# Emission and scheduling of the software-pipelined parts at the end of `adaln_block`

A Trainium2 kernel in Tile, reviewed for correctness before it was run.

## The reference

~~~python
import numpy as np
import jax
import jax.numpy as jnp
def _softmax(x, axis=-1):
    return jax.nn.softmax(x, axis=axis)
def _gelu(x):
    return jax.nn.gelu(x, approximate=True)
def _silu(x):
    return jax.nn.silu(x)
def _sigmoid(x):
    return jax.nn.sigmoid(x)
def _layernorm(x, axis=-1, eps=1e-05):
    m = jnp.mean(x, axis=axis, keepdims=True)
    v = jnp.var(x, axis=axis, keepdims=True)
    return (x - m) / jnp.sqrt(v + eps)
def _scatter_add(tgt, idx, src, axis=0):
    return tgt.at[idx].add(src)
def _segment_sum(src, seg, n):
    return jax.ops.segment_sum(src, seg, n)
kernel_name = 'mk_adaln_d1_jaxref_r8_81eb31'
def setup_inputs(seed: int=0):
    np.random.seed(seed)
    _w = jnp.asarray
    def _L0_attn_setup():
        import jax, jax.numpy as jnp
        import numpy as np
        NUM_HEADS = 4
        CHUNK = 64
        GATE_NORM = 16.0
        EPS = 1e-05
        def _xavier(key, fan_in, fan_out):
            gain = 2.0 ** (-2.5)
            limit = gain * np.sqrt(6.0 / (fan_in + fan_out))
            return jax.random.uniform(key, (fan_in, fan_out), jnp.float32, -limit, limit)
        def _to_chunks(t, B, H, NC, C):
            d = t.shape[-1]
            return t.reshape(B, H, NC, C, d).transpose(2, 0, 1, 3, 4)
        def _gla_forward(x, Wq, Wk, Wv, Wg, gk_w1, gk_w2, gk_b2, g_norm_w, Wo):
            B, L, D = x.shape
            H = NUM_HEADS
            C = CHUNK
            NC = L // C
            q = x @ Wq
            k = x @ Wk
            v = x @ Wv
            gk = jax.nn.log_sigmoid(x @ gk_w1 @ gk_w2 + gk_b2) / GATE_NORM
            def split_heads(t):
                return t.reshape(B, L, H, -1).transpose(0, 2, 1, 3)
            q, k, v, gk = map(split_heads, (q, k, v, gk))
            dk = q.shape[-1]
            scale = dk ** (-0.5)
            qc = _to_chunks(q, B, H, NC, C)
            kc = _to_chunks(k, B, H, NC, C)
            vc = _to_chunks(v, B, H, NC, C)
            gc = _to_chunks(gk, B, H, NC, C)
            Bcum = jnp.cumsum(gc, axis=3)
            causal = jnp.tril(jnp.ones((C, C), jnp.float32))
            def step(Hst, inp):
                qi, ki, vi, bi = inp
                qg = qi * jnp.exp(bi) * scale
                kg = ki * jnp.exp(-bi)
                o_inter = jnp.einsum('bhcd,bhde->bhce', qg, Hst)
                A = jnp.einsum('bhtd,bhsd->bhts', qg, kg) * causal
                o_intra = jnp.einsum('bhts,bhse->bhte', A, vi)
                b_last = bi[:, :, -1:, :]
                kH = ki * jnp.exp(b_last - bi)
                H_new = jnp.exp(b_last).transpose(0, 1, 3, 2) * Hst + jnp.einsum('bhcd,bhce->bhde', kH, vi)
                return (H_new, o_inter + o_intra)
            dv = v.shape[-1]
            H0 = jnp.zeros((B, H, dk, dv), jnp.float32)
            _, oc = jax.lax.scan(step, H0, (qc, kc, vc, Bcum))
            o = oc.transpose(1, 2, 0, 3, 4).reshape(B, H, L, dv)
            o = o.transpose(0, 2, 1, 3)
            rms = jnp.sqrt(jnp.mean(o * o, axis=-1, keepdims=True) + EPS)
            o_n = o / rms * g_norm_w
            g = (x @ Wg).reshape(B, L, H, dv)
            o = o_n * g * jax.nn.sigmoid(g)
            return o.reshape(B, L, H * dv) @ Wo
        key = jax.random.key(seed)
        ks = jax.random.split(key, 8)
        B, L, D = (4, 256, 128)
        Dk, Dv, R = (128, 256, 16)
        x = jax.random.normal(ks[0], (B, L, D), jnp.float32)
        return {'x': x, 'Wq': _xavier(ks[1], D, Dk), 'Wk': _xavier(ks[2], D, Dk), 'Wv': _xavier(ks[3], D, Dv), 'Wg': _xavier(ks[4], D, Dv), 'gk_w1': _xavier(ks[5], D, R), 'gk_w2': _xavier(ks[6], R, Dk), 'gk_b2': jnp.zeros((Dk,), jnp.float32), 'g_norm_w': jnp.ones((Dv // NUM_HEADS,), jnp.float32), 'Wo': _xavier(ks[7], Dv, D)}
    _L0_attn_in = _L0_attn_setup()
    def _L0_ffn_setup():
        import jax, jax.numpy as jnp
        import numpy as np
        D_MODEL = 128
        N_HEADS = 16
        HEAD_DIM = D_MODEL // N_HEADS
        KV_LATENT = 64
        N_EXPERTS = 4
        D_HIDDEN = 4 * D_MODEL
        B, T = (2, 128)
        def rmsnorm(x, w, eps=1e-06):
            return w * (x * jax.lax.rsqrt(jnp.mean(x * x, axis=-1, keepdims=True) + eps))
        def layernorm(x, g, b, eps=1e-05):
            mu = jnp.mean(x, axis=-1, keepdims=True)
            var = jnp.mean((x - mu) ** 2, axis=-1, keepdims=True)
            return (x - mu) * jax.lax.rsqrt(var + eps) * g + b
        def apply_rope(x):
            t, d = (x.shape[2], x.shape[3])
            half = d // 2
            pos = jnp.arange(t, dtype=x.dtype)[:, None]
            inv_freq = 1.0 / 10000.0 ** (jnp.arange(half, dtype=x.dtype) / half)
            ang = pos * inv_freq[None, :]
            sin, cos = (jnp.sin(ang), jnp.cos(ang))
            x1, x2 = (x[..., :half], x[..., half:])
            return jnp.concatenate([x1 * cos - x2 * sin, x1 * sin + x2 * cos], axis=-1)
        def mla_attention(x, Wq, Wdkv, Wuk, Wuv, Wo, ln_g, ln_b):
            b, t, _ = x.shape
            q = (x @ Wq.T).reshape(b, t, N_HEADS, HEAD_DIM).transpose(0, 2, 1, 3)
            latent = layernorm(x @ Wdkv.T, ln_g, ln_b)
            k = (latent @ Wuk.T).reshape(b, t, N_HEADS, HEAD_DIM).transpose(0, 2, 1, 3)
            v = (latent @ Wuv.T).reshape(b, t, N_HEADS, HEAD_DIM).transpose(0, 2, 1, 3)
            q = apply_rope(q)
            k = apply_rope(k)
            scores = jnp.einsum('bhqd,bhkd->bhqk', q, k) / np.sqrt(HEAD_DIM)
            causal = jnp.tril(jnp.ones((t, t), dtype=bool))
            scores = jnp.where(causal, scores, -jnp.inf)
            attn = jax.nn.softmax(scores, axis=-1)
            out = jnp.einsum('bhqk,bhkd->bhqd', attn, v).transpose(0, 2, 1, 3).reshape(b, t, D_MODEL)
            return out @ Wo.T
        def moe(x, gate_w, gate_b, W1, b1, W2, b2):
            logits = x @ gate_w.T + gate_b
            top = jnp.argmax(logits, axis=-1)
            onehot = jax.nn.one_hot(top, N_EXPERTS, dtype=x.dtype)
            h = jax.nn.relu(jnp.einsum('btd,ehd->bteh', x, W1) + b1)
            y = jnp.einsum('bteh,edh->bted', h, W2) + b2
            return jnp.einsum('bted,bte->btd', y, onehot)
        key = jax.random.key(seed)
        ks = jax.random.split(key, 16)
        s = lambda fan_in: 1.0 / np.sqrt(fan_in)
        return {'x': jax.random.normal(ks[0], (B, T, D_MODEL), jnp.float32), 'norm1_w': jnp.ones((D_MODEL,), jnp.float32), 'norm2_w': jnp.ones((D_MODEL,), jnp.float32), 'Wq': jax.random.normal(ks[1], (D_MODEL, D_MODEL), jnp.float32) * s(D_MODEL), 'Wdkv': jax.random.normal(ks[2], (KV_LATENT, D_MODEL), jnp.float32) * s(D_MODEL), 'Wuk': jax.random.normal(ks[3], (D_MODEL, KV_LATENT), jnp.float32) * s(KV_LATENT), 'Wuv': jax.random.normal(ks[4], (D_MODEL, KV_LATENT), jnp.float32) * s(KV_LATENT), 'Wo': jax.random.normal(ks[5], (D_MODEL, D_MODEL), jnp.float32) * s(D_MODEL), 'ln_g': jnp.ones((KV_LATENT,), jnp.float32), 'ln_b': jnp.zeros((KV_LATENT,), jnp.float32), 'gate_w': jax.random.normal(ks[6], (N_EXPERTS, D_MODEL), jnp.float32) * s(D_MODEL), 'gate_b': jnp.zeros((N_EXPERTS,), jnp.float32), 'W1': jax.random.normal(ks[7], (N_EXPERTS, D_HIDDEN, D_MODEL), jnp.float32) * s(D_MODEL), 'b1': jnp.zeros((N_EXPERTS, D_HIDDEN), jnp.float32), 'W2': jax.random.normal(ks[8], (N_EXPERTS, D_MODEL, D_HIDDEN), jnp.float32) * s(D_HIDDEN), 'b2': jnp.zeros((N_EXPERTS, D_MODEL), jnp.float32)}
    _L0_ffn_in = _L0_ffn_setup()
    _L0_c = _w((lambda *s: np.random.randn(*s).astype(np.float32) * 0.05)(32, 128))
    _L0_wmod = _w((lambda *s: np.random.randn(*s).astype(np.float32) * 0.05)(128, 6 * 128) * 128 ** (-0.5))
    _d = {'L0_attn_x': _L0_attn_in['x'], 'L0_attn_Wq': _L0_attn_in['Wq'], 'L0_attn_Wk': _L0_attn_in['Wk'], 'L0_attn_Wv': _L0_attn_in['Wv'], 'L0_attn_Wg': _L0_attn_in['Wg'], 'L0_attn_gk_w1': _L0_attn_in['gk_w1'], 'L0_attn_gk_w2': _L0_attn_in['gk_w2'], 'L0_attn_gk_b2': _L0_attn_in['gk_b2'], 'L0_attn_g_norm_w': _L0_attn_in['g_norm_w'], 'L0_attn_Wo': _L0_attn_in['Wo'], 'L0_ffn_norm1_w': _L0_ffn_in['norm1_w'], 'L0_ffn_norm2_w': _L0_ffn_in['norm2_w'], 'L0_ffn_Wq': _L0_ffn_in['Wq'], 'L0_ffn_Wdkv': _L0_ffn_in['Wdkv'], 'L0_ffn_Wuk': _L0_ffn_in['Wuk'], 'L0_ffn_Wuv': _L0_ffn_in['Wuv'], 'L0_ffn_Wo': _L0_ffn_in['Wo'], 'L0_ffn_ln_g': _L0_ffn_in['ln_g'], 'L0_ffn_ln_b': _L0_ffn_in['ln_b'], 'L0_ffn_gate_w': _L0_ffn_in['gate_w'], 'L0_ffn_gate_b': _L0_ffn_in['gate_b'], 'L0_ffn_W1': _L0_ffn_in['W1'], 'L0_ffn_b1': _L0_ffn_in['b1'], 'L0_ffn_W2': _L0_ffn_in['W2'], 'L0_ffn_b2': _L0_ffn_in['b2'], 'L0_c': _L0_c, 'L0_wmod': _L0_wmod}
    _x0 = _d['L0_attn_x']
    _d['L0_attn_x'] = jax.random.normal(jax.random.fold_in(jax.random.key(seed), 1), (32, 256, 128), dtype=_x0.dtype)
    del _x0
    return _d
def reference(L0_attn_x, L0_attn_Wq, L0_attn_Wk, L0_attn_Wv, L0_attn_Wg, L0_attn_gk_w1, L0_attn_gk_w2, L0_attn_gk_b2, L0_attn_g_norm_w, L0_attn_Wo, L0_ffn_norm1_w, L0_ffn_norm2_w, L0_ffn_Wq, L0_ffn_Wdkv, L0_ffn_Wuk, L0_ffn_Wuv, L0_ffn_Wo, L0_ffn_ln_g, L0_ffn_ln_b, L0_ffn_gate_w, L0_ffn_gate_b, L0_ffn_W1, L0_ffn_b1, L0_ffn_W2, L0_ffn_b2, L0_c, L0_wmod):
    def _L0_attn_ref(x, Wq, Wk, Wv, Wg, gk_w1, gk_w2, gk_b2, g_norm_w, Wo):
        import jax, jax.numpy as jnp
        import numpy as np
        NUM_HEADS = 4
        CHUNK = 64
        GATE_NORM = 16.0
        EPS = 1e-05
        def _xavier(key, fan_in, fan_out):
            gain = 2.0 ** (-2.5)
            limit = gain * np.sqrt(6.0 / (fan_in + fan_out))
            return jax.random.uniform(key, (fan_in, fan_out), jnp.float32, -limit, limit)
        def _to_chunks(t, B, H, NC, C):
            d = t.shape[-1]
            return t.reshape(B, H, NC, C, d).transpose(2, 0, 1, 3, 4)
        def _gla_forward(x, Wq, Wk, Wv, Wg, gk_w1, gk_w2, gk_b2, g_norm_w, Wo):
            B, L, D = x.shape
            H = NUM_HEADS
            C = CHUNK
            NC = L // C
            q = x @ Wq
            k = x @ Wk
            v = x @ Wv
            gk = jax.nn.log_sigmoid(x @ gk_w1 @ gk_w2 + gk_b2) / GATE_NORM
            def split_heads(t):
                return t.reshape(B, L, H, -1).transpose(0, 2, 1, 3)
            q, k, v, gk = map(split_heads, (q, k, v, gk))
            dk = q.shape[-1]
            scale = dk ** (-0.5)
            qc = _to_chunks(q, B, H, NC, C)
            kc = _to_chunks(k, B, H, NC, C)
            vc = _to_chunks(v, B, H, NC, C)
            gc = _to_chunks(gk, B, H, NC, C)
            Bcum = jnp.cumsum(gc, axis=3)
            causal = jnp.tril(jnp.ones((C, C), jnp.float32))
            def step(Hst, inp):
                qi, ki, vi, bi = inp
                qg = qi * jnp.exp(bi) * scale
                kg = ki * jnp.exp(-bi)
                o_inter = jnp.einsum('bhcd,bhde->bhce', qg, Hst)
                A = jnp.einsum('bhtd,bhsd->bhts', qg, kg) * causal
                o_intra = jnp.einsum('bhts,bhse->bhte', A, vi)
                b_last = bi[:, :, -1:, :]
                kH = ki * jnp.exp(b_last - bi)
                H_new = jnp.exp(b_last).transpose(0, 1, 3, 2) * Hst + jnp.einsum('bhcd,bhce->bhde', kH, vi)
                return (H_new, o_inter + o_intra)
            dv = v.shape[-1]
            H0 = jnp.zeros((B, H, dk, dv), jnp.float32)
            _, oc = jax.lax.scan(step, H0, (qc, kc, vc, Bcum))
            o = oc.transpose(1, 2, 0, 3, 4).reshape(B, H, L, dv)
            o = o.transpose(0, 2, 1, 3)
            rms = jnp.sqrt(jnp.mean(o * o, axis=-1, keepdims=True) + EPS)
            o_n = o / rms * g_norm_w
            g = (x @ Wg).reshape(B, L, H, dv)
            o = o_n * g * jax.nn.sigmoid(g)
            return o.reshape(B, L, H * dv) @ Wo
        return _gla_forward(x, Wq, Wk, Wv, Wg, gk_w1, gk_w2, gk_b2, g_norm_w, Wo)
    def _L0_ffn_ref(x, norm1_w, norm2_w, Wq, Wdkv, Wuk, Wuv, Wo, ln_g, ln_b, gate_w, gate_b, W1, b1, W2, b2):
        import jax, jax.numpy as jnp
        import numpy as np
        D_MODEL = 128
        N_HEADS = 16
        HEAD_DIM = D_MODEL // N_HEADS
        KV_LATENT = 64
        N_EXPERTS = 4
        D_HIDDEN = 4 * D_MODEL
        B, T = (2, 128)
        def rmsnorm(x, w, eps=1e-06):
            return w * (x * jax.lax.rsqrt(jnp.mean(x * x, axis=-1, keepdims=True) + eps))
        def layernorm(x, g, b, eps=1e-05):
            mu = jnp.mean(x, axis=-1, keepdims=True)
            var = jnp.mean((x - mu) ** 2, axis=-1, keepdims=True)
            return (x - mu) * jax.lax.rsqrt(var + eps) * g + b
        def apply_rope(x):
            t, d = (x.shape[2], x.shape[3])
            half = d // 2
            pos = jnp.arange(t, dtype=x.dtype)[:, None]
            inv_freq = 1.0 / 10000.0 ** (jnp.arange(half, dtype=x.dtype) / half)
            ang = pos * inv_freq[None, :]
            sin, cos = (jnp.sin(ang), jnp.cos(ang))
            x1, x2 = (x[..., :half], x[..., half:])
            return jnp.concatenate([x1 * cos - x2 * sin, x1 * sin + x2 * cos], axis=-1)
        def mla_attention(x, Wq, Wdkv, Wuk, Wuv, Wo, ln_g, ln_b):
            b, t, _ = x.shape
            q = (x @ Wq.T).reshape(b, t, N_HEADS, HEAD_DIM).transpose(0, 2, 1, 3)
            latent = layernorm(x @ Wdkv.T, ln_g, ln_b)
            k = (latent @ Wuk.T).reshape(b, t, N_HEADS, HEAD_DIM).transpose(0, 2, 1, 3)
            v = (latent @ Wuv.T).reshape(b, t, N_HEADS, HEAD_DIM).transpose(0, 2, 1, 3)
            q = apply_rope(q)
            k = apply_rope(k)
            scores = jnp.einsum('bhqd,bhkd->bhqk', q, k) / np.sqrt(HEAD_DIM)
            causal = jnp.tril(jnp.ones((t, t), dtype=bool))
            scores = jnp.where(causal, scores, -jnp.inf)
            attn = jax.nn.softmax(scores, axis=-1)
            out = jnp.einsum('bhqk,bhkd->bhqd', attn, v).transpose(0, 2, 1, 3).reshape(b, t, D_MODEL)
            return out @ Wo.T
        def moe(x, gate_w, gate_b, W1, b1, W2, b2):
            logits = x @ gate_w.T + gate_b
            top = jnp.argmax(logits, axis=-1)
            onehot = jax.nn.one_hot(top, N_EXPERTS, dtype=x.dtype)
            h = jax.nn.relu(jnp.einsum('btd,ehd->bteh', x, W1) + b1)
            y = jnp.einsum('bteh,edh->bted', h, W2) + b2
            return jnp.einsum('bted,bte->btd', y, onehot)
        x = x + mla_attention(rmsnorm(x, norm1_w), Wq, Wdkv, Wuk, Wuv, Wo, ln_g, ln_b)
        x = x + moe(rmsnorm(x, norm2_w), gate_w, gate_b, W1, b1, W2, b2)
        return x
    x = L0_attn_x
    mod = (_silu(L0_c) @ L0_wmod).reshape(L0_c.shape[0], 6, 1, -1)
    sa, ca, ga, sb, cb, gb = (mod[:, 0], mod[:, 1], mod[:, 2], mod[:, 3], mod[:, 4], mod[:, 5])
    ga = (2 * (ga >= 0) - 1) * jnp.maximum(jnp.abs(ga), 0.25)
    gb = (2 * (gb >= 0) - 1) * jnp.maximum(jnp.abs(gb), 0.25)
    h = _layernorm(x, axis=-1) * (1 + ca) + sa
    x = x + ga * _L0_attn_ref(h, L0_attn_Wq, L0_attn_Wk, L0_attn_Wv, L0_attn_Wg, L0_attn_gk_w1, L0_attn_gk_w2, L0_attn_gk_b2, L0_attn_g_norm_w, L0_attn_Wo)
    h = _layernorm(x, axis=-1) * (1 + cb) + sb
    x = x + gb * _L0_ffn_ref(h, L0_ffn_norm1_w, L0_ffn_norm2_w, L0_ffn_Wq, L0_ffn_Wdkv, L0_ffn_Wuk, L0_ffn_Wuv, L0_ffn_Wo, L0_ffn_ln_g, L0_ffn_ln_b, L0_ffn_gate_w, L0_ffn_gate_b, L0_ffn_W1, L0_ffn_b1, L0_ffn_W2, L0_ffn_b2)
    return x
_drawn_inputs = setup_inputs
def setup_inputs(seed=0):
    import zlib
    import numpy as np
    out = dict(_drawn_inputs(seed))
    spreads = {'L0_attn_gk_b2': (0.0, 0.8),
     'L0_attn_g_norm_w': (1.0, 0.6),
     'L0_ffn_norm1_w': (1.0, 0.2),
     'L0_ffn_norm2_w': (1.0, 0.2),
     'L0_ffn_ln_g': (1.0, 0.2),
     'L0_ffn_ln_b': (0.0, 0.1),
     'L0_ffn_gate_b': (0.0, 0.1),
     'L0_ffn_b1': (0.0, 0.487),
     'L0_ffn_b2': (0.0, 0.351)}
    factors = {'L0_attn_Wq': 6.52,
     'L0_attn_Wk': 6.079,
     'L0_attn_Wv': 6.638,
     'L0_attn_Wg': 5.908,
     'L0_attn_gk_w1': 8.0,
     'L0_attn_gk_w2': 8.0,
     'L0_attn_Wo': 5.605}
    for name, (base, spread) in spreads.items():
        noise = np.random.default_rng([zlib.crc32(name.encode()), seed]).standard_normal(out[name].shape)
        drawn = base * np.exp(spread * noise) if base else spread * noise
        out[name] = jnp.asarray(drawn.astype(out[name].dtype))
    for name, factor in factors.items():
        out[name] = (out[name] * factor).astype(out[name].dtype)
    return out
~~~

## The kernel before

This version passed the check below.

Parts that the change does not touch are left out, as marked.

~~~python
from contextlib import ExitStack
import concourse.bass as bass
import concourse.tile as tile
from concourse import mybir
from concourse._compat import with_exitstack
F32 = mybir.dt.float32
BF16 = mybir.dt.bfloat16
U32 = mybir.dt.uint32
AF = mybir.ActivationFunctionType
ALU = mybir.AluOpType
AX = mybir.AxisListType
PSUM = bass.MemoryType.PSUM
P = 128
L = 256
GH, GDK, GDV = 4, 32, 64
CH = 64
MID = 64
AH, AD = 16, 8
NE, FF = 4, 512
FC = FF // P
LAT = 64
NEG = -(2.0 ** 120)
T = 2 * L
NT = T // P
N_PARTS = {"gla": 17, "front": 8, "core": 17, "route": 5, "finish": 2}
GROUPS = (4, 4, 4, 3, 1)
GT = max(GROUPS) * NT
NBLK = max(GROUPS) * NT + NE - 1
WROW = FF + FC * P + FC + P
# ... lines 30 to 35 left out
def adaln_block(ctx: ExitStack, tc: tile.TileContext, d, out):
    nc = tc.nc
    x_d = d["x"]
    B = x_d.shape[0]
    NSTEP = B // 2
    const = ctx.enter_context(tc.tile_pool(name="const", bufs=1))
    dram = ctx.enter_context(tc.tile_pool(name="dram", bufs=1, space=bass.MemoryType.DRAM))
    nc.scalar.preload_act_table_set("natural_log_exp_and_others")
    def load(name, shape, eng):
        t = const.tile(list(shape), F32, tag="w_" + name, name="w_" + name)
        eng.dma_start(t, d[name])
        return t
    cs = const.tile([P, 1028], F32, name="w_consts")
# ... lines 49 to 55 left out
    cmask = const.tile([P, P], F32, name="cmask")
    su16 = const.tile([P, P], F32, name="su16")
    lu16 = const.tile([P, P], F32, name="lu16")
    first = const.tile([P, 1], F32, name="first")
    nc.gpsimd.memset(first[0:MID, :], 1.0 / 16.0)
    nc.gpsimd.memset(first[MID:P, :], 0.0)
    nc.vector.tensor_scalar(su16, tri, 0.0, None, ALU.is_ge)
    nc.vector.tensor_sub(su16, su16, ident)
    nc.vector.tensor_scalar(cmask, su16, -1.0, 1.0, ALU.mult, ALU.add)
    nc.vector.tensor_scalar(su16, su16, 1.0 / 16.0, None, ALU.mult)
    nc.vector.tensor_scalar(lu16, cmask, 1.0 / 16.0, first, ALU.mult, ALU.subtract)
    cols = load("cols", [P, 21], nc.scalar)
# ... lines 68 to 70 left out
    ):
        t = const.tile([P, n], F32, name=name)
# ... lines 73 to 89 left out
    f_wo = const.tile([P, 2, P], F32, name="f_wo")
# ... lines 91 to 99 left out
    gbb = const.tile([P, NE], F32, name="gbb")
    nc.scalar.dma_start(gbb, d["gb"].partition_broadcast(P))
    eps5 = const.tile([P, 1], F32, name="eps5")
    nc.gpsimd.memset(eps5, 1e-5)
    eps6 = const.tile([P, 1], F32, name="eps6")
    nc.gpsimd.memset(eps6, 1e-6)
    one = const.tile([P, 1], F32, name="one")
    nc.gpsimd.memset(one, 1.0)
    ones3 = const.tile([3, P], BF16, name="ones3")
    nc.gpsimd.memset(ones3, 1.0)
    gkb3 = const.tile([3, P], BF16, name="gkb3")
    rest = const.tile([1, P], F32, name="rest")
    nc.vector.tensor_copy(rest, gkb)
    for k in range(3):
        part = const.tile([1, P], BF16, name=f"part{k}")
        nc.vector.tensor_copy(part, rest)
        nc.vector.tensor_sub(rest, rest, part)
        nc.sync.dma_start(gkb3[k : k + 1, :], part)
    pri = const.tile([P, NE], F32, name="pri")
    for e in range(NE):
        nc.gpsimd.memset(pri[:, e : e + 1], float(NE - e))
    before = const.tile([P, P], BF16, name="before")
    nc.gpsimd.memset(before, 1.0)
    nc.gpsimd.affine_select(before, before, [[1, P]], ALU.is_gt, 0.0, base=0, channel_multiplier=-1)
    onesb = const.tile([P, P], BF16, name="onesb")
    nc.gpsimd.memset(onesb, 1.0)
    none = const.tile([P, NE], F32, name="none")
    nc.gpsimd.memset(none, 0.0)
    zrow = const.tile([NBLK, P], F32, name="zrow")
    nc.gpsimd.memset(zrow, 0.0)
    identb = const.tile([P, P], BF16, name="identb")
    nc.vector.tensor_copy(identb, ident)
    mask = const.tile([P, P], BF16, name="mask")
    nc.vector.tensor_copy(mask, tri)
    maskT = const.tile([P, P], BF16, name="maskT")
    nc.gpsimd.memset(maskT, 0.0)
    nc.gpsimd.affine_select(maskT, maskT, [[1, P]], ALU.is_ge, NEG, base=0, channel_multiplier=-1)
    selc = const.tile([P, 4], F32, name="selc")
# ... lines 138 to 140 left out
    sel = const.tile([P, 4, P], BF16, name="sel")
    nc.vector.tensor_copy(sel, bc(selc, 2, P))
    nmx = [const.tile([P, 2, 4, 32], BF16, name=f"nmx{b}") for b in range(2)]
# ... lines 144 to 146 left out
    for k in range(2):
        vm = const.tile([P, NT, AH, 32], F32, name=f"vm{k}")
# ... lines 149 to 159 left out
    saT = const.tile([P, B], F32, name="saT")
    caT = const.tile([P, B], F32, name="caT")
    w12 = const.tile([P, P], F32, name="w12")
    mod_d = dram.tile([B, 4 * P], F32, name="mod_d")
    with tc.tile_pool(name="setup", bufs=1) as setup, tc.tile_pool(
        name="setup_ps", bufs=1, space=PSUM
    ) as setup_ps:
        def temp(name, shape):
            return setup.tile(list(shape), F32, tag=name, name=name)
# ... lines 169 to 172 left out
        w12_ps = setup_ps.tile([P, P], F32, name="w12_ps")
# ... lines 174 to 180 left out
        modT_ps = setup_ps.tile([P, 2 * B], F32, name="modT_ps")
# ... lines 182 to 186 left out
        nc.vector.tensor_copy(saT, modT_ps[:, 0:B])
        nc.vector.tensor_scalar(caT, modT_ps[:, B : 2 * B], 1.0, None, ALU.add)
        mod_ps = setup_ps.tile([B, 4 * P], F32, name="mod_ps")
        nc.tensor.matmul(mod_ps, lhsT=scT, rhs=wmod[:, 2 * P : 6 * P], start=True, stop=True)
        mrow = temp("mrow", [B, 4, P])
        for j in (0, 3):
# ... lines 193 to 196 left out
            nc.vector.tensor_scalar(sg, m, 0.0, 2.0, ALU.is_ge, ALU.mult)
            nc.vector.tensor_scalar(sg, sg, -1.0, None, ALU.add)
            nc.vector.scalar_tensor_tensor(mrow[:, j, :], mag, 0.25, sg, ALU.max, ALU.mult)
        nc.vector.tensor_copy(mrow[:, 1, :], mod_ps[:, P : 2 * P])
        nc.vector.tensor_scalar(mrow[:, 2, :], mod_ps[:, 2 * P : 3 * P], 1.0, None, ALU.add)
        nc.sync.dma_start(mod_d, mrow.rearrange("b k f -> b (k f)"))
    wtab = dram.tile([P * NE, WROW], F32, name="wtab")
# ... lines 204 to 210 left out
    io = ctx.enter_context(tc.tile_pool(name="io", bufs=2))
    wk = ctx.enter_context(tc.tile_pool(name="wk", bufs=1))
    pp = ctx.enter_context(tc.tile_pool(name="pp", bufs=5))
    ex = ctx.enter_context(tc.tile_pool(name="ex", bufs=3))
    st = ctx.enter_context(tc.tile_pool(name="st", bufs=4))
    ps_sc = ctx.enter_context(tc.tile_pool(name="ps_sc", bufs=1, space=PSUM))
    ps_ge = ctx.enter_context(tc.tile_pool(name="ps_ge", bufs=4, space=PSUM))
    def ps(name):
        return ps_ge.tile([P, 512], F32, tag="ps", name=name)
    def sc(name):
        return ps_sc.tile([P, 4, 512], F32, tag="sc", name=name)
    def rsqrt(v, n, eps, scale, name):
        r = st.tile([P, n], F32, tag=f"r{n}", name=name)
# ... lines 224 to 226 left out
    def normalise(dst, src, name):
        s6 = st.tile([P, NT, 6], F32, tag="s6", name=f"s6{name}")
        mv = st.tile([P, NT, 2], F32, tag="mv", name=f"mv{name}")
# ... lines 230 to 238 left out
    def rms_normalise(dst, src, name):
        sq = wk.tile([P, NT, P], F32, tag="sq", name=f"sq{name}")
        nc.scalar.activation(sq, src, AF.Square)
        ss = st.tile([P, NT], F32, tag="ss", name=f"ss{name}")
        nc.vector.tensor_reduce(ss, sq, AX.X, ALU.add)
        r = rsqrt(ss, NT, eps6, 1.0 / P, f"rr{name}")
        for i in range(NT):
            nc.vector.tensor_scalar(dst[:, i, :], src[:, i, :], r[:, i : i + 1], None, ALU.mult)
    def transposed(src, name, width=P):
        pt = ps(f"tp{name}")
# ... lines 249 to 252 left out
    def fetch(s):
        xt = io.tile([P, NT, P], F32, tag="x", name=f"x{s}")
# ... lines 255 to 259 left out
    def fetch_mod(s, name, k, n):
        mod = io.tile([P, 2, n, P], F32, tag=f"mod_{name}", name=f"mod_{name}{s}")
# ... lines 262 to 266 left out
    def gla(s):
        xt = state[s]["x"]
        ga = fetch_mod(s, "a", 0, 1)
        xh = wk.tile([P, NT, P], F32, tag="xn", name=f"xh{s}", bufs=2)
# ... lines 271 to 273 left out
        hT = wk.tile([P, T], F32, tag="hT", name=f"hT{s}")
# ... lines 275 to 288 left out
        ls = wk.tile([P, 512], F32, tag="ls", name=f"ls{s}")
        log_sigmoid(ls, z)
        yield
        sig = wk.tile([P, 2, 512], F32, tag="sig", name=f"sig{s}")
# ... lines 293 to 304 left out
        kv = wk.tile([P, NT, P + L], F32, tag="kv", name=f"kv{s}")
# ... lines 306 to 331 left out
        kh = wk.tile([P, 2, P], F32, tag="kh", name=f"kh{s}")
        nc.scalar.activation(kh.rearrange("p b f -> p (b f)"), rev[:, 0:L], AF.Exp)
        ed = st.tile([P, 2], F32, tag="ed", name=f"ed{s}")
# ... lines 335 to 338 left out
        eb = wk.tile([P, T], F32, tag="eb", name=f"eb{s}")
        nc.scalar.activation(eb, bT, AF.Exp)
        kg = wk.tile([P, T], F32, tag="kg", name=f"kg{s}")
# ... lines 342 to 347 left out
        qg = wk.tile([P, T], F32, tag="qg", name=f"qg{s}")
# ... lines 349 to 352 left out
        hst = wk.tile([P, 2, L], F32, tag="hst", name=f"hst{s}")
# ... lines 354 to 363 left out
        am = wk.tile([P, GH, NT, P], F32, tag="am", name=f"am{s}")
# ... lines 365 to 378 left out
        ss = st.tile([P, 16], F32, tag="oss", name=f"oss{s}")
        op = []
        for b in range(2):
# ... lines 382 to 395 left out
            osq = wk.tile([P, 512], F32, tag="sq", name=f"osq{s}_{b}")
# ... lines 397 to 403 left out
        osb = wk.tile([P, 2, 512], F32, tag="osb", name=f"osb{s}")
# ... lines 405 to 412 left out
        oT = wk.tile([P, 2, 2, L], F32, tag="oT", name=f"oT{s}")
# ... lines 414 to 432 left out
        x1 = wk.tile([P, NT, P], F32, tag="x1", name=f"x1{s}", bufs=3)
# ... lines 434 to 441 left out
    def front(s):
        x1 = state[s]["x1"]
        mod = fetch_mod(s, "b", 1, 2)
        h2 = wk.tile([P, NT, P], F32, tag="h2", name=f"h2{s}", bufs=2)
# ... lines 446 to 450 left out
        xn = wk.tile([P, NT, P], F32, tag="xn", name=f"xn{s}", bufs=2)
# ... lines 452 to 454 left out
        xnT = wk.tile([P, T], F32, tag="xnT", name=f"xnT{s}")
        nc.scalar.activation(xnT, pt, AF.Copy, scale=n1w)
        yield
        def rotary(w, rhs, name, dst):
            parts = []
            for j, tab in enumerate((cos, sin)):
                r_ps = ps(f"{name}{j}")
                nc.tensor.matmul(r_ps, lhsT=w[:, j, :], rhs=rhs, start=True, stop=True)
                t = wk.tile([P, 2, L], F32, tag=f"rot{j}", name=f"rot{name}{j}")
# ... lines 464 to 472 left out
        lat = wk.tile([P, NT, LAT], F32, tag="lat", name=f"latn{s}")
        normalise(lat, l_ps[:, 0 : NT * LAT].rearrange("p (i f) -> p i f", i=NT), f"l{s}")
        yield
        qm = wk.tile([P, 4, T], F32, tag="qm", name=f"qm{s}", bufs=2)
        rotary(f_wq, xnT, f"q{s}_", qm[:, 3, :])
        for j in range(4):
            nc.vector.tensor_scalar(qm[:, j, :], qm[:, 3, :], jm[:, j : j + 1], None, ALU.mult)
        yield
        pt = transposed(lat, f"l{s}", LAT)
        latT = wk.tile([LAT, T], F32, tag="latT", name=f"latT{s}")
        nc.vector.tensor_scalar(latT, pt[0:LAT, :], lng, lnb, ALU.mult, ALU.add)
        yield
        kT = wk.tile([P, T], F32, tag="akT", name=f"akT{s}", bufs=2)
# ... lines 486 to 494 left out
    def core(s):
        h2, qm, kT = (state[s][k] for k in ("h2", "qm", "kT"))
        vm = vms[s % 2][0]
        attT = wk.tile([P, 2, T], F32, tag="attT", name=f"attT{s}")
# ... lines 499 to 520 left out
        def turned_maxima(b):
# ... lines 522 to 524 left out
            t_ps = ps_ge.tile([P, 1024], BF16, tag="ps", name=f"nt{s}_{b}")
# ... lines 526 to 529 left out
            nmT = wk.tile([P, L], BF16, tag="nmT", name=f"nmT{s}_{b}", bufs=2)
            nc.vector.tensor_copy(nmT, t_ps[:, 0:L])
            return nmT
        def probabilities(b, nmT, kb, j0):
            per, q0 = (2, 0) if kb == 0 else (4, P)
            t0, nq = b * L, L - q0
            banks = sc(f"t{s}_{b}{kb}{j0}")
# ... lines 537 to 556 left out
            pT = pp.tile([P, 4, 512], F32, tag="pT", name=f"pT{s}_{b}{kb}{j0}", bufs=3)
            nc.scalar.activation(pT, banks, AF.Exp, scale=AD ** -0.5)
            return pT
        def values(b, h, o, pair, later):
            for kb in range(2):
                for i in range(2):
                    for g in range(4):
                        hd = 4 * g + 2 * h + i
                        if kb == 0:
                            rhs, q0 = pair[:, g, i * L : (i + 1) * L], 0
                        else:
                            rhs, q0 = later[:, g, (2 * h + i) * P : (2 * h + i + 1) * P], P
                        nc.tensor.matmul(
# ... lines 570 to 574 left out
        def divided(b, o):
            sums = wk.tile([P, 512], F32, tag="sums", name=f"sums{s}_{b}")
# ... lines 577 to 583 left out
        nm = [
            st.tile([P, 2, 4, 4], F32, tag=f"nm{b}", name=f"nm{s}_{b}", bufs=2) for b in range(2)
# ... lines 586 to 629 left out
        x3 = wk.tile([P, NT, P], F32, tag="x3", name=f"x3{s}", bufs=2)
# ... lines 631 to 636 left out
    def group_of(s):
        return next(g for g in groups if g["first"] <= s < g["first"] + g["n"])
    def gate(s):
        return fetch_mod(s, "g", 3, 1)[:, :, 0, :]
    def route(s):
# ... lines 642 to 644 left out
        if k == 0:
            g["oh"] = st.tile([P, n, NT + 1, NE], BF16, tag="oh", name=f"oh{s}", bufs=2)
            nc.gpsimd.memset(g["oh"], 0.0)
            g["slot"] = st.tile([P, n, NT], F32, tag="slot", name=f"slot{s}", bufs=2)
            g["count"] = none
            g["xs"] = dram.tile([n * T, P], F32, name=f"xs{s}")
            g["ys"] = dram.tile([g["nb"] * P, P], F32, name=f"ys{s}")
            g["perm"] = dram.tile([g["nb"] * P, 1], F32, name=f"perm{s}")
            nc.sync.dma_start(
                g["perm"].rearrange("(b p) o -> b (p o)", p=P), zrow[0 : g["nb"], :]
            )
        xn = wk.tile([P, NT, P], F32, tag="xm", name=f"xm{s}")
        rms_normalise(xn, x3, f"d{s}")
        nc.sync.dma_start(
            g["xs"][k * T : (k + 1) * T].rearrange("(i p) f -> p i f", p=P), xn
        )
        yield
        pt = transposed(xn, f"d{s}")
        xT = wk.tile([P, T], F32, tag="xmT", name=f"xmT{s}")
        nc.scalar.activation(xT, pt, AF.Copy, scale=n2w)
        base = wk.tile([P, NT, P], F32, tag="base", name=f"base{s}")
        gb = gate(s)
        nc.gpsimd.tensor_mul(
            base.rearrange("p (b i) f -> p b i f", b=2),
            x3.rearrange("p (b i) f -> p b i f", b=2), bc(gb, 2, 2),
        )
        nc.gpsimd.tensor_add(base, base, x1)
        kept = dram.tile([P, NT * P], F32, name=f"kept{s}")
        nc.sync.dma_start(kept, base.rearrange("p i f -> p (i f)"))
        yield
        g_ps = ps(f"gate{s}")
        for i in range(NT):
            nc.tensor.matmul(
                g_ps[:, i * NE : (i + 1) * NE], lhsT=xT[:, i * P : (i + 1) * P], rhs=gw,
                start=True, stop=True,
            )
        lg = st.tile([P, NT, NE], F32, tag="lg", name=f"lg{s}")
        nc.vector.tensor_add(
            lg, g_ps[:, 0 : NT * NE].rearrange("p (i e) -> p i e", i=NT), bc(gbb, 1, NT)
        )
        mx = st.tile([P, NT], F32, tag="mx", name=f"mx{s}")
        nc.vector.tensor_reduce(mx, lg, AX.X, ALU.max)
        nc.vector.tensor_tensor(lg, lg, bc(mx, 2, NE), ALU.is_equal)
        nc.vector.tensor_mul(lg, lg, bc(pri, 1, NT))
        nc.vector.tensor_reduce(mx, lg, AX.X, ALU.max)
        oh = g["oh"][:, k]
        nc.vector.tensor_tensor(oh[:, 0:NT], lg, bc(mx, 2, NE), ALU.is_equal)
        yield
        r_ps = ps(f"rank{s}")[:, 0 : (NT + 1) * NE]
        nc.tensor.matmul(
            r_ps, lhsT=before, rhs=oh.rearrange("p i e -> p (i e)"), start=True, stop=False
        )
        for i in range(NT):
            nc.tensor.matmul(
                r_ps[:, (i + 1) * NE :], lhsT=onesb, rhs=bc(oh[:, i], 1, NT - i),
                start=False, stop=(i == NT - 1),
            )
        rank = st.tile([P, NT + 1, NE], F32, tag="rank", name=f"rank{s}")
        nc.vector.tensor_add(
            rank, r_ps.rearrange("p (i e) -> p i e", e=NE), bc(g["count"], 1, NT + 1)
        )
        g["count"] = rank[:, NT]
        mine = st.tile([P, NT, NE], F32, tag="mine", name=f"mine{s}")
        nc.vector.tensor_mul(mine, rank[:, 0:NT], oh[:, 0:NT])
        nc.vector.tensor_reduce(g["slot"][:, k], mine, AX.X, ALU.add)
        del state[s]
        state[s] = {"kept": kept}
    def tables(g):
        n, nb = g["n"], g["nb"]
        s, nj = g["first"], g["n"] * NT
        def temp(name, shape, dt=F32, bufs=1):
            return st.tile(list(shape), dt, tag=f"t_{name}", name=f"{name}{s}", bufs=bufs)
        over = temp("over", [P, NE, GT])[:, :, 0:nj]
        nc.vector.tensor_tensor(over, bc(g["count"], 2, nj), bc(jrow[:, 0:nj], 1, NE), ALU.is_gt)
        blocks = temp("blocks", [P, NE])
        nc.vector.tensor_reduce(blocks, over, AX.X, ALU.add)
        end = temp("end", [P, NE])
        nc.gpsimd.memset(end[:, 0:1], 0.0)
        for e in range(NE - 1):
            nc.vector.tensor_add(end[:, e + 1 : e + 2], end[:, e : e + 1], blocks[:, e : e + 1])
        shift = temp("shift", [P, NE])
        nc.vector.tensor_scalar(shift, end, float(P), None, ALU.mult)
        moved = temp("moved", [P, GT, NE])[:, 0:nj].rearrange("p (k i) e -> p k i e", i=NT)
        for k in range(n):
            nc.vector.tensor_mul(moved[:, k], g["oh"][:, k, 0:NT], bc(shift, 1, NT))
        place = temp("place", [P, GT])[:, 0:nj].rearrange("p (k i) -> p k i", i=NT)
        nc.vector.tensor_reduce(place, moved, AX.X, ALU.add)
        yidx = temp("yidx", [P, GT], U32, 2)
        nc.vector.tensor_add(
            yidx[:, 0:nj].rearrange("p (k i) -> p k i", i=NT), place, g["slot"]
        )
        puts = []
        for i in range(nj):
            now = nc.gpsimd.indirect_dma_start(
                out=g["perm"][:], out_offset=bass.IndirectOffsetOnAxis(ap=yidx[:, i : i + 1], axis=0),
                in_=tok[:, i : i + 1], in_offset=None,
            )
            for was in puts:
                tc.declare_no_dep(now.ins, was.ins, reason="places differ")
            puts.append(now)
        ge = temp("ge", [P, NE - 1, NBLK])[:, :, 0:nb]
        nc.vector.tensor_tensor(ge, bc(blk[:, 0:nb], 1, NE - 1), bc(end[:, 1:NE], 2, nb), ALU.is_ge)
        expert = temp("expert", [P, NBLK])[:, 0:nb]
        nc.vector.tensor_reduce(expert, ge.rearrange("p e b -> p b e"), AX.X, ALU.add)
        widx = temp("widx", [P, NBLK], U32, 2)
        nc.vector.tensor_scalar(widx[:, 0:nb], expert, 1.0, pcol, ALU.mult, ALU.add)
        prow = temp("prow", [NBLK, P])
        nc.sync.dma_start(prow[0:nb, :], g["perm"].rearrange("(b p) o -> b (p o)", p=P))
        pt = ps(f"perm{s}")
        nc.tensor.transpose(pt[:, 0:nb], prow[0:nb, :], ident[0:nb, 0:nb])
        xidx = temp("xidx", [P, NBLK], U32, 2)
        nc.vector.tensor_copy(xidx[:, 0:nb], pt[:, 0:nb])
        g.update(widx=widx, xidx=xidx, yidx=yidx)
    def gather(g, b):
        s = g["first"]
        w = ex.tile([P, WROW], F32, tag="w", name=f"w{s}_{b}")
        nc.gpsimd.indirect_dma_start(
            out=w, out_offset=None, in_=wtab[:],
            in_offset=bass.IndirectOffsetOnAxis(ap=g["widx"][:, b : b + 1], axis=0),
        )
        x = ex.tile([P, P], F32, tag="x", name=f"xb{s}_{b}")
        nc.gpsimd.indirect_dma_start(
            out=x, out_offset=None, in_=g["xs"][:],
            in_offset=bass.IndirectOffsetOnAxis(ap=g["xidx"][:, b : b + 1], axis=0),
        )
        return w, x
    def experts(g):
        s, nb = g["first"], g["nb"]
        tables(g)
        yield
        yield
        ahead = [gather(g, 0)]
        yield
        yield
        for b in range(nb):
            w, x = ahead.pop(0)
            if b + 1 < nb:
                ahead.append(gather(g, b + 1))
            pt = ps(f"xt{s}_{b}")
            nc.tensor.transpose(pt[:, 0:P], x, ident)
            xT = ex.tile([P, P], F32, tag="xT", name=f"xT{s}_{b}")
            nc.vector.tensor_scalar(xT, pt[:, 0:P], n2w, None, ALU.mult)
            h_ps = ps(f"h{s}_{b}")
            for c in range(FC):
                nc.tensor.matmul(
                    h_ps[:, c * P : (c + 1) * P], lhsT=w[:, c * P : (c + 1) * P], rhs=xT,
                    start=True, stop=True,
                )
            yield
            ht = ex.tile([P, FC, P], F32, tag="ht", name=f"ht{s}_{b}", bufs=2)
            for c in range(FC):
                bias = w[:, FF + FC * P + c : FF + FC * P + c + 1]
                h = h_ps[:, c * P : (c + 1) * P]
                if c % 2:
                    nc.scalar.activation(ht[:, c], h, AF.Relu, bias=bias)
                else:
                    nc.vector.tensor_scalar(ht[:, c], h, bias, 0.0, ALU.add, ALU.max)
            y_ps = ps(f"y{s}_{b}")
            for c in range(FC):
                nc.tensor.matmul(
                    y_ps[:, 0:P], lhsT=ht[:, c], rhs=w[:, FF + c * P : FF + (c + 1) * P],
                    start=(c == 0), stop=(c == FC - 1),
                )
            y = ex.tile([P, P], F32, tag="y", name=f"y{s}_{b}")
            nc.vector.tensor_add(y, y_ps[:, 0:P], w[:, WROW - P :])
            nc.sync.dma_start(g["ys"][b * P : (b + 1) * P, :], y)
            yield
    def finish(s):
        g = group_of(s)
        gb = gate(s)
        base = io.tile([P, NT, P], F32, tag="back", name=f"back{s}", bufs=1)
        nc.sync.dma_start(base.rearrange("p i f -> p (i f)"), state[s]["kept"])
        res = io.tile([P, NT, P], F32, tag="res", name=f"res{s}")
        for i in range(NT):
            at = g["yidx"][:, (s - g["first"]) * NT + i :][:, 0:1]
            nc.gpsimd.indirect_dma_start(
                out=res[:, i, :], out_offset=None, in_=g["ys"][:],
                in_offset=bass.IndirectOffsetOnAxis(ap=at, axis=0),
            )
        yield
        resv = res.rearrange("p (b i) f -> p b i f", b=2)
        nc.gpsimd.tensor_mul(resv, resv, bc(gb, 2, 2))
        nc.gpsimd.tensor_add(res, res, base)
        nc.sync.dma_start(
            out[2 * s : 2 * s + 2].rearrange("b (i p) f -> p b i f", p=P), resv
        )
        del state[s]
    order = []
    for s in range(NSTEP):
        order.append((s - 3.0, fetch, s, None))
        for part, start, span in (
            (gla, s - 2.3, 1.0), (front, s - 1.15, 1.0), (core, float(s), 1.0),
            (route, s + 1.05, 0.5),
        ):
            n, run = N_PARTS[part.__name__], part(s)
            order += [(start + i * span / n, part, s, run) for i in range(n)]
    for g in groups:
        last = g["first"] + g["n"] - 1
        start, span = last + 1.7, 2.5 if last < NSTEP - 2 else 1.0
        n, run = 2 * g["nb"] + 5, experts(g)
        order += [(start + i * span / n, experts, g["first"], run) for i in range(n)]
        for k in range(g["n"]):
            s, run = g["first"] + k, finish(g["first"] + k)
            at = start + span + 0.2 * k
            order += [(at, finish, s, run), (at + 0.3, finish, s, run)]
    order.sort(key=lambda x: x[0])
    for _, part, s, run in order:
        if run is None:
            part(s)
        else:
            next(run, None)
def _constants():
    import numpy as np
    a = np.arange(P)
    same = (a[:, None] // CH) == (a[None, :] // CH)
    upto = same & (a[:, None] <= a[None, :])
    after = same & (a[:, None] > a[None, :])
    bd = (a[:, None] // GDK) == (np.arange(L)[None, :] // GDV)
    tri = np.where(a[None, :] <= a[:, None], 0.0, NEG)
    half = AD // 2
    freq = (1.0 / np.float32(10000.0) ** (np.arange(half, dtype=np.float32) / np.float32(half)))
    ang = np.arange(L, dtype=np.float32)[None, :] * freq.astype(np.float32)[a % half][:, None]
    cos, sin = np.cos(ang.astype(np.float64)), np.sin(ang.astype(np.float64))
    sin = np.where((a % AD < half)[:, None], -sin, sin)
    sc = AD ** -0.5
    jm = (a[:, None] // AD) % 4 == np.arange(4)[None, :]
    parts = [np.eye(P), upto / 16.0, after / 16.0, upto, bd, tri, cos * sc, sin * sc, cos, sin, jm]
    return np.ascontiguousarray(np.concatenate(parts, axis=1).astype(np.float32))
def kernel(**inputs):
    import numpy as np
    import concourse.bacc as bacc
    from concourse.bass_utils import run_bass_kernel_spmd as run
    w = {k[3:]: np.asarray(v) for k, v in inputs.items()}
    swap = np.arange(P).reshape(AH, 2, AD // 2)[:, ::-1].reshape(P)
    def col(v):
        c = np.zeros((P, 1), v.dtype)
        c[: v.size, 0] = v
        return c
    wq, wk = w["ffn_Wq"], w["ffn_Wuk"]
    arrays = {
        "x": w["attn_x"],
        "cT": w["c"].T,
        "wmod": w["wmod"],
        "consts": _constants(),
        "cols": np.concatenate(
            [
                col(np.concatenate([w["attn_g_norm_w"]] * 2)), col(w["ffn_norm1_w"]),
                col(w["ffn_norm2_w"]), col(w["ffn_ln_g"]), col(w["ffn_ln_b"]),
                w["ffn_b1"].reshape(NE * FF // P, P).T,
            ],
            axis=1,
        ),
        "a_wq": w["attn_Wq"],
        "a_wkv": np.concatenate([w["attn_Wk"], w["attn_Wv"]], axis=1),
        "a_wg": w["attn_Wg"],
        "gk1T": w["attn_gk_w1"].T,
        "gk2": w["attn_gk_w2"],
        "gkb": w["attn_gk_b2"][None, :],
        "a_wo": w["attn_Wo"].reshape(2, P, P).transpose(1, 0, 2),
        "f_wq": np.stack([wq.T, wq[swap].T], axis=1),
        "f_wd": w["ffn_Wdkv"].T,
        "f_wk": np.stack([wk.T, wk[swap].T], axis=1),
        "f_wv": w["ffn_Wuv"].T,
        "f_wo": w["ffn_Wo"].T,
        "gw": w["ffn_gate_w"].T,
        "gb": w["ffn_gate_b"],
        "b2": w["ffn_b2"],
        "w1": w["ffn_W1"].transpose(2, 0, 1),
        "w2": w["ffn_W2"].reshape(NE, P, FF // P, P).transpose(3, 0, 2, 1),
    }
    arrays = {f"in_{k}": np.ascontiguousarray(v) for k, v in arrays.items()}
    nc = bacc.Bacc("TRN2", target_bir_lowering=False, num_devices=1)
    aps = {
        k[3:]: nc.dram_tensor(k, v.shape, mybir.dt.from_np(v.dtype), kind="ExternalInput").ap()
        for k, v in arrays.items()
    }
    shape = w["attn_x"].shape
    out = nc.dram_tensor("out_0", shape, F32, kind="ExternalOutput").ap()
    with tile.TileContext(nc) as tc:
        adaln_block(tc, aps, out)
    r = run(nc, [arrays], core_ids=[0])
    return r.results[0]["out_0"]
~~~

## The change

The kernel is already written as a hand-timed software pipeline: `order` gives every part of `fetch`, `gla`, `front`, `core`, `route`, `experts` and `finish` a start time, and the sorted list interleaves steps and expert groups. The change runs that list inside `tc.manual_schedule()`, so that instructions follow the written order instead of being rearranged by Tile's priority scheduler. The arithmetic, the tiles and the pools stay as they are. The aim is to make the interleave chosen by the start times the one that the engines execute.

~~~diff
--- before.py
+++ after.py
@@ -847,13 +847,14 @@
             s, run = g["first"] + k, finish(g["first"] + k)
             at = start + span + 0.2 * k
             order += [(at, finish, s, run), (at + 0.3, finish, s, run)]
     order.sort(key=lambda x: x[0])
-    for _, part, s, run in order:
-        if run is None:
-            part(s)
-        else:
-            next(run, None)
+    with tc.manual_schedule():
+        for _, part, s, run in order:
+            if run is None:
+                part(s)
+            else:
+                next(run, None)
 def _constants():
     import numpy as np
     a = np.arange(P)
     same = (a[:, None] // CH) == (a[None, :] // CH)
~~~

## The check

The check is the build for the chip, then a run in the instruction-level simulator with its race detector on. The run must end, and the outputs must be finite and agree with the reference within bounds. The ways it can end:

A. it passes
B. a data race: two accesses to the same memory (SBUF, PSUM or DRAM) that nothing orders, a PSUM bank conflict among them
C. a semaphore race: a wait that different increments can meet, or an increment or clear that is not ordered with a wait and can change what the wait sees
D. deadlock or hang: instructions wait on each other for ever, whether the build finds the cycle, the simulator stops, or the run times out
E. NaN or inf turns up in an output or on the way
F. wrong values: finite, but they differ from the reference by more than the check allows
G. a read of memory that was never written or still holds another tile's data, or an access out of bounds
H. the build refuses the kernel: no space, an operand or instruction that the hardware rules do not allow, or a check of the builder such as low-precision accumulation
I. the chip stops the program with an error

## The review, before the run

No operand, shape, dtype, constant or index changes. The diff removes one freedom: Tile could move ready work ahead of an instruction that was waiting for a slot. Dependencies and semaphores are still generated by Tile. The question is whether the written order fits the pools without that freedom. If it does not, a first write waits for a slot whose last reader comes later in the same order.

**Least trusted place: tag `back` in `finish`.** The tile is `base = io.tile([P, NT, P], F32, tag="back", name=f"back{s}", bufs=1)`, so there is one slot.
- Part 0 writes it with `nc.sync.dma_start(base.rearrange(...), state[s]["kept"])`.
- Part 1 reads it with `nc.gpsimd.tensor_add(res, res, base)`.
- The parts are placed by `at = start + span + 0.2 * k` and `(at + 0.3, finish, s, run)`.

For group 0, `last` = 3, so `start + span` = 4.7 + 2.5 = 7.2.

| time | part | effect on `back` |
|---|---|---|
| 7.2 | finish(0) part 0 | `back0` takes the slot |
| 7.4 | finish(1) part 0 | `back1` needs the slot |
| 7.5 | finish(0) part 1 | last read of `back0` |

In written order `back1` is first written before `back0` is last read: two live tiles and one slot. The old scheduler could hold back the DMA of `back1` and let the Pool add at 7.5 go first. In strict order the add cannot pass the DMA, and the DMA cannot get its slot before the add. The same pattern occurs in every group with n ≥ 2.

**Second suspect: `h2`, `bufs=2`.** It is created in `front(s)` at s − 1.15 and unpacked by `core(s)`, whose last part is at s + 16/17 = s + 0.94. `front(s+2)` starts at s + 0.85. If the residual add that makes `x3` sits in the last core part, three `h2` tiles are live with two slots. The lines that would settle this are left out.

**Third suspect: PSUM tag `ps`, four slots.** `experts` keeps `h_ps` over a `yield`. `gla` appears to keep per-batch outputs in `op`, and `core` accumulates in `o`. Their sum in written order cannot be closed from the visible lines. Banks fit: four for `sc` and four for `ps`.

**Checked and fitting in written order:**
- `x`, 2 slots: lives from s − 3 to about s − 1.36, so at most two are live.
- `x1`, 3 slots: about s − 1.36 to s + 1.15; the fourth arrives at s + 1.64.
- `x3`, 2 slots: about s + 0.94 to s + 1.15.
- `res`, 2 slots: consecutive finishes overlap in pairs only.
- `mod_g`, 2 slots: two finishes overlap at x.4–x.5, x.6–x.7 and x.8–x.9 for the first three groups, and at 16.9–17.0 and 17.1–17.2 for group 3. The gate fetch in `route` is at x.15, outside all of these.
- `w` and the gathered `x` in `ex`, 3 slots: one block of lookahead, two live.
- `yidx`, 2 slots: groups 3 and 4 overlap from 16.7, exactly two.
- `oh` and `slot`: at most two groups are live.

**Races, values, uninitialised reads.** Tile still tracks RAW, WAR and WAW. The `declare_no_dep` calls on the `perm` scatters are unchanged, and their places differ. `perm` is zeroed before the scatters, and `ys`, `xs` and `kept` are written before they are read in the list. Accumulation groups and their `start` flags are unchanged, so numerics are too.

**Remaining doubt.** It lies in how strict the manual order is. If only the order within each engine were kept, the SP queue could wait at `back1` while Pool moved on to the add at 7.5, and `back` alone might survive. The `h2` overlap could still block an engine on its own later instruction. A strict global order fails while the kernel is being built, when no slot can be granted.

Chances: A 17%, B 2%, C 1%, D 72%, E 1%, F 1%, G 2%, H 3%, I 1%.

Forecast: D.

## The result

The version deadlocked.

~~~text
DeadlockException: Deadlock detected!
Tile h22_1369 (needed by I-1383, InstTensorScalarPtr from kernel.py::236) is waiting for a slot of tag 'h2' of pool 'wk' (bufs=2); all of that tag's slots are held by h20_497, h21_782.
If the tiles on a line above must be live at the same time, raise bufs= for their tag or give some of them another tag.
  line 924, in kernel: with tile.TileContext(nc) as tc:
~~~

## Why

**The fault.** The change puts the emission loop under `with tc.manual_schedule():`. The start times in `order` then have to fit the slot counts as written. For tag `h2` they do not: three tiles are live at once and there are two slots.

**The tiles.** The line `h2 = wk.tile([P, NT, P], F32, tag="h2", name=f"h2{s}", bufs=2)` in `front(s)` gives the names, so h20, h21 and h22 belong to steps 0, 1 and 2. The waiting instruction comes from kernel.py line 236, which falls inside `normalise`. The tile is then handed to `core(s)`, which unpacks `h2, qm, kT`. The visible body of `route` uses `x3` and `x1` and no `h2`.

**The order.** `front` parts stand at s − 1.15 + i/8 and `core` parts at s + i/17.

| time | part | `h2` |
|---|---|---|
| −1.15 | front(0), part 0 | h20 takes a slot |
| −0.15 | front(1), part 0 | h21 takes a slot |
| 0.824 | core(0), part 14 | |
| 0.85 | front(2), part 0 | h22 needs a slot |
| 0.882 | core(0), part 15 | |
| 0.941 | core(0), part 16 | |
| 0.975 | front(2), part 1 | |

In code order the waiter, h22's first write, fits part 0 of front(2) at 0.85. One part later, at 0.975, core(0) would already have been emitted whole. h21 cannot go first, because core(1) starts only at 1.0. For h20 still to hold its slot, a reader must stand after 0.85. Among the parts that visibly take `h2` of step 0, those are parts 15 and 16 of core(0). The end of `core`, where `x3` is made, fits that, but those lines are left out.

So the earlier instruction waits for a slot that only a later one frees, and the later one may not overtake it. Without `manual_schedule`, core(0)'s last reads could be issued before the write of h22, and that version passed. The exception names line 924, the TileContext block, so the cycle is found during the build.

`qm` has the same two slots and also runs from `front` to `core`, yet it fits. At least two `yield` lines stand before its allocation, so qm of step 2 comes at 1.1 or later, after core(0).

**Repair.** No repair is shown. Removing the `with` line gives back the version that passed. To keep the written order, the smallest change for the reported tag is `bufs=3` on `h2`, not run. It should cure this cycle: if `core` holds the last reader, h20 is free after the part at 0.941 and h23 comes at 1.85, so at most three are live. It costs 4 × 128 × 4 = 2 KiB more per partition, and nothing shown says whether that fits.

It may not be enough, above all if the order is global. Tag `back` has `bufs=1`, with finish(0) at 7.2, finish(1) at 7.4 and the last read of `back0` at 7.5. That is the same pattern, and two slots would do there. This is not run either: the build stopped at `h2` first.

**Not settled.** The run does not show whether the manual order is global or only per engine. It does not name the exact reader of h20. It does not show whether PSUM tag `ps`, or tags whose use lies in the left-out lines, would block after `h2`.

## On a chip

Nothing reaches a chip, because the builder stops before a program exists. If this order were emitted with the matching waits, it would hang there too where the last reader of h20 stands behind the write of h22 on the same engine, or depends on an instruction that does; the lines shown do not settle that. The Trainium skill, "Debugging Trainium Hangs", gives an unsatisfiable set of dependencies or semaphore waits as a cause of kernel hangs.

## The review in hindsight

The forecast D was right, for the right reason: without reordering, a first write waits for a slot whose last reader comes later in the written order. The deciding numbers are in the second suspect, "`front(s+2)` starts at s + 0.85" against core's last part at "s + 0.94". With s = 0 these are exactly the tiles in the message.

The real flaw is the ranking. The review called `back` the least trusted place and put `h2` second. A strict order is met from the front, and h22 is needed at 0.85 while `back1` is needed only at 7.4. If both are faults, `h2` must be reported first. The review left the position of h2's last reader open, which was fair, since those lines are left out.

The `back` finding is neither confirmed nor refuted, because the build never got that far. The doubt over global or per-engine order also remains open.

## What to carry to other kernels

When a change fixes the instruction order that a scheduler used to rearrange, treat every tag's `bufs` as a new constraint. For each tag, list first write and last read in the written order and count the tiles live at each first write. A slot count that passed with reordering proves nothing for the fixed order. Start with tiles that live across several pipeline parts and are written in the first part of their producer, and check the earliest overlap first, because a strict order is met from the front.
